# A change to a kernel

A Trainium2 kernel in raw Bass. Each change is traced through the code before it is run; then its result is given, and at the end why.

## The inputs

From the reference program:

~~~python
kernel_name = 'mk_conv_attn_hybrid_d2_conv_nhwc512_r2_f02397'
~~~

The reference program's inputs, by name, type and shape:

~~~text
x: float32 [8, 56, 56, 256]
L0_conv_W_u: float32 [512, 256]
L0_conv_b_u: float32 [512]
L0_conv_W_v: float32 [512, 256]
L0_conv_b_v: float32 [512]
L0_conv_W_o: float32 [256, 512]
L0_conv_b_o: float32 [256]
L0_conv_rpe_in_w: float32 [256, 2]
L0_conv_rpe_in_b: float32 [256]
L0_conv_rpe_h_w: float32 [3, 256, 256]
L0_conv_rpe_h_b: float32 [3, 256]
L0_conv_rpe_out_w: float32 [512, 256]
L0_conv_rpe_out_b: float32 [512]
L1_attn_W_qkv: float32 [768, 256]
L1_attn_W_proj: float32 [256, 256]
L1_attn_b_proj: float32 [256]
L1_ffn_fc1_w: float32 [1024, 256]
L1_ffn_fc1_b: float32 [1024]
L1_ffn_fc2_w: float32 [128, 1024]
L1_ffn_fc2_b: float32 [128]
~~~

## The kernel

This version passes the check below. Parts that the changes do not touch are left out, as marked.

~~~python
from contextlib import ExitStack
import numpy as np
import concourse.bass as bass
from concourse import mybir
F32 = mybir.dt.float32
ACT = mybir.ActivationFunctionType
ALU = mybir.AluOpType
AX = mybir.AxisListType
BATCH, SIDE, CH = 8, 56, 256
TOKENS = SIDE * SIDE
WIDE = 512
POINTS = 2 * SIDE
# ... lines 13 to 16 left out
HALVES = CH // 128
CHUNK_ROWS = 8
CHUNK = CHUNK_ROWS * SIDE
CHUNKS = TOKENS // CHUNK
TILE = 2 * SIDE
TILES = CHUNK // TILE
# ... lines 23 to 25 left out
HEAD = 32
HIDDEN = 1024
V_SCALE = float((HEAD ** -0.5) * CH // 8)
RMS_EPS = 1e-08
GN_EPS = 1e-05
ATT_EPS = 1e-06
# ... lines 32 to 34 left out
def shape_constants():
# ... lines 36 to 46 left out
    c["col_fwd"] = np.stack([np.concatenate([np.cos(w), np.sin(w)], 0), np.concatenate([-np.sin(w), np.cos(w)], 0)], 1)
    w = angles(tap, full)
    c["col_taps"] = np.stack([np.cos(w), np.sin(w), -np.sin(w)], 1)
    w = angles(full, pos)
    c["col_inv"] = np.stack([np.concatenate([np.cos(w), np.sin(w)], 1), np.concatenate([-np.sin(w), np.cos(w)], 1)], 1) / POINTS
    w = angles(freq, pos)
    weight = np.where((freq == 0) | (freq == SIDE), 1.0, 2.0)[:, None] / POINTS
    edge = np.where((freq == 0) | (freq == SIDE), 0.0, 1.0)[:, None]
    c["row_inv"] = np.concatenate([weight * np.cos(w), -weight * edge * np.sin(w)], 0)
    c["ident"] = np.eye(128)
    c["ones"] = np.ones((128, 128))
# ... lines 58 to 63 stand in the diff
    c["pair_down"] = pair.reshape(HALVES, 128, 128).transpose(1, 0, 2)
    c["pair_up"] = pair.T
    c["pair_tok"] = np.kron(np.eye(SIDE), np.ones((2, 1)))
    at = np.linspace(0.0, 1.0, CH, dtype=np.float32) * np.float32(CH // 2 - 1)
    lo = np.clip(np.floor(at).astype(np.int32), 0, CH // 2 - 2)
    frac = at - lo.astype(np.float32)
    interp = np.zeros((CH, CH // 2), np.float32)
    interp[np.arange(CH), lo] += np.float32(1.0) - frac
    interp[np.arange(CH), lo + 1] += frac
    c["interp"] = interp.reshape(HALVES, 128, 128).transpose(1, 0, 2)
# ... lines 74 to 76 left out
class Tools:
# ... lines 78 to 86 left out
    def sb(self, name, shape):
        return self.phase.enter_context(self.nc.sbuf_tensor(f"{self.tag}_{name}", shape, F32))
    def ps(self, name, shape):
        return self.phase.enter_context(self.nc.psum_tensor(f"{self.tag}_{name}_ps", shape, F32))
    def sem(self, name):
        self.semaphores.append(self.nc.alloc_semaphore(name=f"{self.tag}_{name}"))
        return self.semaphores[-1]
def kernel_rows_phase(nc, d):
    with Tools(nc, "kr") as T:
# ... lines 96 to 114 left out
        consts_in, squared, rectified, rooted, eps_added, inverted, normed = (
            T.sem(n) for n in ("consts_in", "squared", "rectified", "rooted", "eps_added", "inverted", "normed"))
# ... lines 117 to 239 left out
def columns_phase(nc, d):
    with Tools(nc, "co") as T:
# ... lines 242 to 251 left out
        v_ps = [T.ps(f"v{i}", [128, 2 * WIDE]) for i in range(2)]
# ... lines 253 to 255 left out
        consts_in, taps_loaded, taps_mm, spec_ready, fwd_mm, multiplied, combined, inv_mm, y_ready = (T.sem(n) for n in names)
# ... lines 257 to 281 left out
                def step(k, more):
                    if more:
                        sp.wait_ge(taps_mm, k + 1)
                        load_taps(sp, k + 1)
                    for pair in range(PAIRS):
                        if more:
                            sp.wait_ge(fwd_mm, k * BATCH + 2 * pair + 2)
                            load_v(sp, k + 1, pair)
                        sp.wait_ge(y_ready, k * BATCH + 2 * pair + 2)
                        store_y(sp, k, pair)
# ... lines 292 to 346 left out
                def step(k, i, more):
                    for b in range(BATCH):
                        if b == BATCH // 2 and more:
                            spectrum(k + 1, 1 - i)
                        act.wait_ge(inv_mm, k * BATCH + b + 1)
                        if b % 2 == 0:
                            act.wait_ge(y_stored[b // 2], k * 32)
                        nc.scalar.activation(y_out[:, b, :], y_ps[b % 2][:2 * SIDE, :], ACT.Copy).then_inc(y_ready, 1)
# ... lines 355 to 361 left out
                def step(k, i):
                    dve.wait_ge(spec_ready, k + 1)
                    for b in range(BATCH):
                        dve.wait_ge(fwd_mm, k * BATCH + b + 1)
                        dve.wait_ge(combined, k * BATCH + max(b - 1, 0))
                        nc.vector.tensor_tensor(direct[b % 2][:], v_ps[b % 2][:POINTS, :], spec[i][:, :2 * WIDE], ALU.mult)
                        nc.vector.tensor_tensor(cross[b % 2][:], v_ps[b % 2][:POINTS, :], spec[i][:, WIDE:],
                                                ALU.mult).then_inc(multiplied, 1)
# ... lines 370 to 375 left out
                def step(k):
                    for b in range(BATCH):
                        pool.wait_ge(multiplied, k * BATCH + b + 1)
                        pool.wait_ge(inv_mm, k * BATCH + max(b - 1, 0))
                        nc.gpsimd.tensor_tensor(prod[b % 2][:, :WIDE], direct[b % 2][:, :WIDE], direct[b % 2][:, WIDE:], ALU.subtract)
                        nc.gpsimd.tensor_tensor(prod[b % 2][:, WIDE:], cross[b % 2][:, :WIDE], cross[b % 2][:, WIDE:],
                                                ALU.add).then_inc(combined, 1)
# ... lines 383 to 386 left out
def stats_phase(nc, d):
    with Tools(nc, "st") as T:
        ident, group_mean = T.sb("ident", [128, 128]), T.sb("group_mean", [128, 128])
# ... lines 390 to 397 left out
        consts_in, transposed, measured, chain, group_mm, rooted, row_mm, rows_made, rows_stored = (
            T.sem(n) for n in ("consts_in", "transposed", "measured", "chain", "group_mm", "rooted", "row_mm",
                               "rows_made", "rows_stored"))
        seen = T.sem("seen")
        x_loaded = [T.sem(f"x_loaded{i}") for i in range(CHUNKS)]
        LINKS = 8
        with nc.Block() as block:
# ... lines 405 to 415 left out
            def _(pe):
                pe.wait_ge(consts_in, 32)
                with pe.Fori(0, BATCH) as b:
# ... lines 419 to 432 left out
                    for i, col in enumerate((scale, shift)):
                        for h in range(HALVES):
                            at = (i * HALVES + h) * 128
# ... lines 436 to 477 left out
def project_phase(nc, d):
    with Tools(nc, "pr") as T:
        w_v = T.sb("w_v", [128, HALVES, WIDE])
        v_bias = T.sb("v_bias", [TILE, WIDE])
        ident = T.sb("ident", [128, 128])
# ... lines 483 to 494 left out
        v_ps = [T.ps(f"v{i}", [128, 512]) for i in range(2)]
# ... lines 496 to 500 left out
        loaded = [T.sem(f"loaded{u}") for u in range(2)]
# ... lines 502 to 675 left out
def mix_phase(nc, d):
    with Tools(nc, "mx") as T:
# ... lines 678 to 682 left out
        ident = T.sb("ident", [128, 128])
# ... lines 684 to 692 left out
        t1 = [T.sb(f"t1{u}", [TILE, TILES, CH]) for u in range(2)]
# ... lines 694 to 697 left out
        n1_t = [T.sb(f"n1_t{u}", [128, HALVES, CHUNK]) for u in range(2)]
        BLOCKS = WIDE // 128
# ... lines 700 to 721 left out
        with nc.Block() as block:
# ... lines 723 to 795 left out
                def step(before, now, after):
                    if after:
                        gate_mm(*after, range(0, 2))
                    if before:
                        transpose_norm(*before)
                    if after:
                        gate_mm(*after, range(2, BLOCKS))
                    output_mm(*now)
                    if after:
                        inverse_rows(*after)
# ... lines 806 to 836 left out
                def step(before, now, after):
                    if after:
                        gates(*after, range(0, 2))
                    if before:
                        take_norm(*before)
                    if after:
                        gates(*after, range(2, BLOCKS))
                    if before:
                        store_norm(*before)
                    roots(*now)
# ... lines 847 to 854 left out
            def _(dve):
                def mixes(s, u):
# ... lines 857 to 859 left out
                    for c in range(BLOCKS):
                        dve.wait_ge(y_mm, g * BLOCKS + c + 1)
                        nc.vector.tensor_tensor(mixed[u][:, c, :], gate[u][:, c, :], y_ps[c][:, :CHUNK],
                                                ALU.mult).then_inc(mixed_ready, 1)
                def take_norm(s, u):
# ... lines 865 to 867 left out
                    nc.vector.tensor_copy(n1_t[u][:, 1, :], o_ps[1][:, :CHUNK]).then_inc(nt1_ready, 1)
                def residual_norm(s, u):
# ... lines 870 to 872 left out
                    for pair in range(TILES // 2):
                        dve.wait_ge(o_mm, 2 * g + pair + 1)
                        nc.vector.tensor_tensor(t1[u][:, 2 * pair:2 * pair + 2, :],
                                                o_ps[pair][:TILE, :].rearrange("p (t c) -> p t c", t=2),
                                                resid[u][:, 2 * pair:2 * pair + 2, :], ALU.add).then_inc(t1_ready, 1)
# ... lines 878 to 887 left out
                    nc.vector.tensor_scalar(var[u][:], moments[u][:, :, 1], LN_EPS, None, ALU.add).then_inc(var_ready, 1)
                def normalise(s, u):
                    g = 2 * s + u
                    dve.wait_ge(rooted, g + 1)
                    nc.vector.reciprocal(inv[u][:], root[u][:]).then_inc(inverted, 1)
                    dve.wait_ge(inverted, g + 1)
                    nc.vector.scalar_tensor_tensor(out=shift[u][:], in0=moments[u][:, :, 0], scalar=-1.0, in1=inv[u][:],
                                                   op0=ALU.mult, op1=ALU.mult).then_inc(shift_ready, 1)
# ... lines 896 to 901 left out
                def step(before, now, after):
                    if before:
                        take_norm(*before)
                    residual_norm(*now)
                    if after:
                        mixes(*after)
                    normalise(*now)
                mixes(0, 0)
                all_steps(dve, step)
                take_norm(PAIRS - 1, 1)
def attention_phase(nc, d):
    with Tools(nc, "at") as T:
# ... lines 914 to 982 stand in the diff
                        pool.wait_ge(t1_loaded[j % 2], (b * PER_SLOT[j % 2] + j // 2 + 1) * 16)
                        nc.gpsimd.tensor_tensor(t1[j % 2][:], t1[j % 2][:], p_bias[:].unsqueeze(1).to_broadcast([TILE, TILES, CH]),
                                                ALU.add).then_inc(t1_biased, 1)
            @block.tensor
# ... lines 987 to 1207 stand in the diff
        PAIRS_T = CHUNK // 2
        fc1_raw = T.sb("fc1_raw", [128, HALVES, HIDDEN])
        interp = T.sb("interp", [128, HALVES, 128])
        fc1 = T.sb("fc1", [128, HIDDEN])
        fc1_bias = T.sb("fc1_bias", [128, NB])
        fc2 = T.sb("fc2", [128, NB, 128])
        fc2_bias = T.sb("fc2_bias", [128, 1])
        pair_tok = T.sb("pair_tok", [TILE, SIDE])
        pair_down = T.sb("pair_down", [128, HALVES, 128])
        pair_up = T.sb("pair_up", [128, CH])
        t2 = [T.sb(f"t2{u}", [TILE, TILES, CH]) for u in range(2)]
# ... lines 1219 to 1232 left out
        (consts_in, fc1_mm, fc1_ready, measured, aggregated, var_ready, rooted, inverted, shift_ready, n2_ready, base_ready,
         pairs_mm, pairs_ready, low_mm, low_ready, hid_mm, hid_ready, new_mm, change_ready, up_mm, out_ready) = (
            T.sem(n) for n in ("consts_in", "fc1_mm", "fc1_ready", "measured", "aggregated", "var_ready", "rooted", "inverted",
                               "shift_ready", "n2_ready", "base_ready", "pairs_mm", "pairs_ready", "low_mm", "low_ready",
                               "hid_mm", "hid_ready", "new_mm", "change_ready", "up_mm", "out_ready"))
        loaded, stored = ([T.sem(f"{n}{u}") for u in range(2)] for n in ("loaded", "stored"))
        seen = T.sem("seen")
# ... lines 1240 to 1249 left out
        with nc.Block() as block:
            @block.sync
            def _(sp):
                for tile, name in loads:
                    sp.dma_start(tile[:], d[name]).then_inc(consts_in, 16)
# ... lines 1255 to 1258 left out
                        sp.dma_start(t2[u][:], d["t2_tiles"][s * 2 + u]).then_inc(loaded[u], 16)
# ... lines 1260 to 1420 left out
def program(nc, d):
    def scratch(name, shape):
# ... lines 1423 to 1431 left out
    scratch("t2_tiles", (chunks, TILE, TILES, CH))
# ... lines 1433 to 1468 left out
~~~

## The check

Each version is built for the chip and then run in the instruction-level simulator with its race detector on. The run must end, and the outputs must be finite and agree with the reference within bounds. A version can fail by a data race, a semaphore race, a deadlock, NaN or inf, wrong values, a read of memory that it has not written, or a refusal by the build. The simulator fills memory that was never written with NaN and refuses most reads of bytes that still belong to an earlier tile. The race detector takes semaphore waits and drains, with what follows from them, as order. Queue order serves between TensorE's matmuls and transposes, except in the row-tile case below; on another engine it does not order a compute instruction's write after an earlier compute instruction's read, whatever the distance. It also counts as data races, when nothing orders them, two engines on one PSUM bank and 32-partition quadrant, reads included; two matmuls from different row tiles of one tiling mode into one bank and quadrant; and two Pool instructions in which different Q7 cores both read or both write the same 16 partitions, the cores being counted from each operand's start partition. A wait on an engine's compute instruction covers its earlier compute instructions. Most reads of SBUF or PSUM bytes last written under another tensor's name are refused, padding included.

## Change 1, to the kernel above

~~~diff
--- before.py
+++ after.py
@@ -58,6 +58,12 @@
     c["mean_ch"] = np.full((128, 128), 1.0 / CH)
     c["group_mean"] = np.kron(np.eye(16), np.full((8, 8), 1.0 / 8))
     c["same_head"] = np.kron(np.eye(128 // HEAD), np.ones((HEAD, HEAD)))
+    heads = np.kron(np.eye(128 // HEAD), np.ones((1, HEAD)))
+    blocks = np.stack([np.kron(np.eye(4)[x][:, None], heads) for x in range(4)], 0)
+    c["row_head"] = np.tile(blocks, (1, CHUNKS, 1)).transpose(2, 0, 1)
+    spread = np.stack([np.kron(np.eye(CHUNKS)[j][:, None], blocks[x]) for j in range(CHUNKS) for x in range(4)], 1)
+    c["spread"] = spread
+    c["z_rows"] = spread.reshape(-1, CHUNKS, 4, 128).sum(1)[:, 2:]
     p, q = np.meshgrid(np.arange(TAPS_PAD) - (SIDE - 1), tap, indexing="ij")
     c["coords"] = np.stack([p.ravel(), q.ravel()], 0)
     pair = np.kron(np.eye(CH // 2), np.ones((2, 1))) * 0.5
@@ -914,69 +920,83 @@
         NT = CHUNKS * TILES
         HB = 128 // HEAD
         BLOCKS = 4
+        SETS = BLOCKS * HB
+        COMPACT = CHUNKS * SETS
+        AHEAD = COMPACT - SETS
+        STRIDE = 2 * COMPACT - SETS
         w_qkv = T.sb("w_qkv", [128, HALVES, 3 * CH])
         w_proj = T.sb("w_proj", [128, HALVES, CH])
         p_bias = T.sb("p_bias", [TILE, CH])
         ident = T.sb("ident", [128, 128])
         same_head = T.sb("same_head", [128, 128])
-        ones = T.sb("ones", [128, 128])
+        row_head = T.sb("row_head", [128, BLOCKS, COMPACT])
+        spread = T.sb("spread", [COMPACT, CHUNKS * BLOCKS, 128])
+        z_rows = T.sb("z_rows", [COMPACT, HALVES, 128])
         n_t = [T.sb(f"n_t{i}", [128, HALVES, CHUNK]) for i in range(2)]
-        qk = T.sb("qk", [TILE, NT, 2 * CH])
+        qk_t = T.sb("qk_t", [128, BLOCKS, TOKENS])
+        k = T.sb("k", [TILE, NT, CH])
         v = T.sb("v", [TILE, NT, CH])
-        qk_t = T.sb("qk_t", [128, BLOCKS, TOKENS])
-        part = T.sb("part", [128, BLOCKS, CHUNKS])
+        part, part2 = (T.sb(n, [128, BLOCKS, CHUNKS]) for n in ("part", "part2"))
         total, total_eps, total2, total2_eps = (T.sb(n, [128, BLOCKS]) for n in ("total", "total_eps", "total2", "total2_eps"))
-        sel, sel2, weighted = (T.sb(n, [128, BLOCKS, HB]) for n in ("sel", "sel2", "weighted"))
-        const, const2 = T.sb("const", [TILE, BLOCKS * HB]), T.sb("const2", [TILE, BLOCKS * HB])
-        flow = T.sb("flow", [TILE, NT, BLOCKS * HB])
-        inv_flow = T.sb("inv_flow", [TILE, NT, BLOCKS * HB])
-        kept = T.sb("kept", [TILE, NT, BLOCKS * HB])
-        clipped, source = T.sb("clipped", [TILE, NT, 2 * HB]), T.sb("source", [TILE, NT, 2 * HB])
-        alloc, factor = T.sb("alloc", [TILE, NT, 2 * HB]), T.sb("factor", [TILE, NT, 2 * HB])
-        z, z_inv = T.sb("z", [128, 2 * HB]), T.sb("z_inv", [128, 2 * HB])
-        kv_scale, kv = T.sb("kv_scale", [128, HALVES, 128]), T.sb("kv", [128, HALVES, 128])
-        upd = [T.sb(f"upd{i}", [TILE, CH]) for i in range(2)]
-        upd_t = [T.sb(f"upd_t{i}", [128, HALVES, TILE]) for i in range(2)]
+        sel = T.sb("sel", [128, AHEAD + BLOCKS * (STRIDE + HB)])
+        const, const2 = T.sb("const", [COMPACT, 1]), T.sb("const2", [COMPACT, 1])
+        flow, inv_flow, kept, clipped, alloc, factor, source = (T.sb(n, [COMPACT, CHUNK]) for n in (
+            "flow", "inv_flow", "kept", "clipped", "alloc", "factor", "source"))
+        source_tok = T.sb("source_tok", [TILE, TILES, COMPACT])
+        scratch = T.sb("scratch", [128, CHUNK])
+        z_part, z_inv, z_factor = T.sb("z_part", [COMPACT, 1]), T.sb("z_inv", [128, HALVES]), T.sb("z_factor", [128, HALVES])
+        kv = T.sb("kv", [128, HALVES, 128])
+        fb = [T.sb(f"fb{i}", [128, CHUNK]) for i in range(2)]
+        upd_t = [T.sb(f"upd_t{i}", [128, HALVES, CHUNK]) for i in range(2)]
         t1 = [T.sb(f"t1{i}", [TILE, TILES, CH]) for i in range(2)]
         t2 = [T.sb(f"t2{i}", [TILE, TILES, CH]) for i in range(2)]
         bank = [T.ps(f"bank{i}", [128, 512]) for i in range(8)]
-        qk_ps, v_ps, turn_ps = bank[0:2], bank[2:4], bank[4:8]
-        flow_ps, const_ps, sums_ps, kept_ps, const2_ps, z_ps = bank[0], bank[1], bank[2], bank[3], bank[4], bank[5]
-        kv_ps = bank[6:8]
-        upd_ps, updt_ps, proj_ps = bank[0:2], bank[2:4], bank[4:6]
-        (consts_in, qk_mm, v_mm, qk_ready, v_ready, turned, odd_out, even_out, summed, link, flow_mm, sums_mm, kept_mm, z_mm,
-         alloc_ready, source_ready, v_scaled, kv_mm, upd_mm, upd_ready, updt_mm, updt_ready, proj_mm, t1_biased, t2_ready) = (
-            T.sem(n) for n in (
-                "consts_in", "qk_mm", "v_mm", "qk_ready", "v_ready", "turned", "odd_out", "even_out", "summed", "link", "flow_mm",
-                "sums_mm", "kept_mm", "z_mm", "alloc_ready", "source_ready", "v_scaled", "kv_mm", "upd_mm", "upd_ready", "updt_mm",
-                "updt_ready", "proj_mm", "t1_biased", "t2_ready"))
+        qt_ps, flow_ps, kept_ps, sum_ps, kt_ps = bank[0:2], bank[2], bank[3], bank[4:6], bank[6:8]
+        turn_ps, z_ps, kv_ps = bank[0], bank[1], bank[2:4]
+        fb_ps, upd_ps, proj_ps = bank[0:2], bank[4:6], bank[6:8]
+        CONST = CHUNK
+        (consts_in, cleared, qt_mm, qt_ready, kt_mm, k_ready, v_ready, const_mm, flow_mm, spread_mm, sum_ready, kept_mm, link,
+         alloc_ready, source_ready, turn_mm, turned, z_mm, v_scaled, kv_mm, fb_mm, fb_ready, upd_mm, upd_ready, proj_mm,
+         t1_biased, t2_ready) = (T.sem(n) for n in (
+             "consts_in", "cleared", "qt_mm", "qt_ready", "kt_mm", "k_ready", "v_ready", "const_mm", "flow_mm", "spread_mm",
+             "sum_ready", "kept_mm", "link", "alloc_ready", "source_ready", "turn_mm", "turned", "z_mm", "v_scaled", "kv_mm",
+             "fb_mm", "fb_ready", "upd_mm", "upd_ready", "proj_mm", "t1_biased", "t2_ready"))
         n_loaded, t1_loaded, t2_stored = ([T.sem(f"{n}{i}") for i in range(2)] for n in ("n_loaded", "t1_loaded", "t2_stored"))
+        QT, UPDS, SUMS = CHUNKS * BLOCKS, CHUNKS * HALVES, CHUNKS * TILES // 2
         PER_SLOT = [(CHUNKS + 1) // 2, CHUNKS // 2]
-        LINKS = 18
         ALL_LINKS = {name: i + 1 for i, name in enumerate((
-            "total", "total_eps", "sel", "const", "flow", "inv_flow", "weighted", "total2", "total2_eps", "sel2", "const2",
-            "kept", "clipped", "factor", "z", "z_inv", "kv_scale", "kv"))}
+            "total", "total_eps", "sel", "const", "flow", "inv_flow", "total2", "total2_eps", "sel2", "const2",
+            "kept", "clipped", "factor", "z_inv", "z_factor", "kv"))}
+        LINKS = len(ALL_LINKS)
         loads = [(w_qkv, "w_qkv"), (w_proj, "w_proj"), (p_bias, "p_bias"), (ident, "ident"), (same_head, "same_head"),
-                 (ones, "ones")]
+                 (row_head, "row_head"), (spread, "spread"), (z_rows, "z_rows")]
         head_mask = same_head[:, 0:128:HEAD]
         def wait_link(eng, b, name):
             eng.wait_ge(link, b * LINKS + ALL_LINKS[name])
-        def slot_free(b, j, per=1):
-            return (b * CHUNKS + max(j - 1, 0)) * per
+        def window(x, j):
+            at = AHEAD + x * STRIDE - j * SETS
+            return sel[:, at:at + COMPACT]
+        sel_heads = sel[:, AHEAD:].rearrange("p (x w) -> p x w", x=BLOCKS)[:, :, :HB]
         with nc.Block() as block:
             @block.sync
             def _(sp):
                 for tile, name in loads:
                     sp.dma_start(tile[:], d[name]).then_inc(consts_in, 16)
                 with sp.Fori(0, BATCH) as b:
+                    for i in range(2 * CHUNKS):
+                        if i < 2:
+                            sp.wait_ge(kt_mm, b * NT)
+                        elif i < CHUNKS + 2:
+                            sp.wait_ge(qt_mm, b * QT + (i - 1) * BLOCKS)
+                        else:
+                            sp.wait_ge(kt_mm, b * NT + (i - CHUNKS - 1) * TILES)
+                        sp.dma_start(n_t[i % 2][:], d["n1_t"][b * CHUNKS + i % CHUNKS]).then_inc(n_loaded[i % 2], 16)
                     for j in range(CHUNKS):
-                        sp.wait_ge(v_mm, slot_free(b, j, TILES))
-                        sp.dma_start(n_t[j % 2][:], d["n1_t"][b * CHUNKS + j]).then_inc(n_loaded[j % 2], 16)
-                    for j in range(CHUNKS):
-                        sp.wait_ge(t2_ready, slot_free(b, j, TILES))
+                        sp.wait_ge(t2_ready, b * SUMS + max(j - 1, 0) * TILES // 2)
                         sp.dma_start(t1[j % 2][:], d["t1_tiles"][b * CHUNKS + j]).then_inc(t1_loaded[j % 2], 16)
             @block.gpsimd
             def _(pool):
+                nc.gpsimd.memset(sel[:], 0.0).then_inc(cleared, 1)
                 pool.wait_ge(consts_in, 16 * len(loads))
                 with pool.Fori(0, BATCH) as b:
                     for j in range(CHUNKS):
@@ -987,221 +1007,259 @@
             def _(pe):
                 pe.wait_ge(consts_in, 16 * len(loads))
                 with pe.Fori(0, BATCH) as b:
-                    def turn(j):
-                        pe.wait_ge(qk_ready, (b * CHUNKS + j + 1) * TILES)
-                        pe.wait_ge(odd_out, (b * CHUNKS + j) * 2)
-                        pe.wait_ge(even_out, (b * CHUNKS + j) * 2)
-                        if j == 0:
-                            pe.wait_ge(t2_ready, b * NT)
+                    def loaded(i):
+                        pe.wait_ge(n_loaded[i % 2], (b * CHUNKS + i // 2 + 1) * 16)
+                    def project_t(j):
+                        loaded(j)
                         for x in range(BLOCKS):
-                            for t in range(TILES):
-                                last = nc.tensor.transpose(turn_ps[x][:, t * TILE:(t + 1) * TILE],
-                                                           qk[:, j * TILES + t, x * 128:(x + 1) * 128], ident[:TILE, :TILE])
-                            last.then_inc(turned, 1)
-                    pe.wait_ge(upd_ready, b * NT)
-                    pe.wait_ge(updt_ready, b * NT)
-                    for j in range(CHUNKS):
-                        pe.wait_ge(n_loaded[j % 2], (b * PER_SLOT[j % 2] + j // 2 + 1) * 16)
-                        for t in range(TILES):
-                            n = j * TILES + t
-                            lhs = [n_t[j % 2][:, h, t * TILE:(t + 1) * TILE] for h in range(HALVES)]
-                            pe.wait_ge(qk_ready, b * NT + max(n - 1, 0))
+                            n = BLOCKS * j + x
+                            if n >= 2:
+                                pe.wait_ge(qt_ready, b * QT + n - 1)
+                            else:
+                                pe.wait_ge(qt_ready, b * QT)
+                                pe.wait_ge(fb_ready, b * UPDS)
                             for h in range(HALVES):
-                                last = nc.tensor.matmul(qk_ps[n % 2][:TILE, :], lhs[h], w_qkv[:, h, :2 * CH],
-                                                        start=h == 0, stop=h == HALVES - 1)
-                            last.then_inc(qk_mm, 1)
+                                last = nc.tensor.matmul(qt_ps[n % 2][:, :CHUNK], w_qkv[:, h, x * 128:(x + 1) * 128],
+                                                        n_t[j % 2][:, h, :], start=h == 0, stop=h == HALVES - 1)
+                            last.then_inc(qt_mm, 1)
+                    def project(j):
+                        i = CHUNKS + j
+                        loaded(i)
+                        for n in range(j * TILES, (j + 1) * TILES):
+                            t = n % TILES
+                            pe.wait_ge(k_ready, b * NT + max(n - 1, 0))
                             pe.wait_ge(v_ready, b * NT + max(n - 1, 0))
                             for h in range(HALVES):
-                                last = nc.tensor.matmul(v_ps[n % 2][:TILE, :CH], lhs[h], w_qkv[:, h, 2 * CH:],
-                                                        start=h == 0, stop=h == HALVES - 1)
-                            last.then_inc(v_mm, 1)
-                            if t == 0 and j:
-                                turn(j - 1)
-                    turn(CHUNKS - 1)
-                    def head_sums(selection, const_bank, out_bank, done):
+                                last = nc.tensor.matmul(kt_ps[n % 2][:TILE, :], n_t[i % 2][:, h, t * TILE:(t + 1) * TILE],
+                                                        w_qkv[:, h, CH:], start=h == 0, stop=h == HALVES - 1)
+                            last.then_inc(kt_mm, 1)
+                    def head_sums(sums, out_bank, done):
                         for x in range(BLOCKS):
-                            nc.tensor.matmul(const_bank[:TILE, x * HB:(x + 1) * HB], ones[:, :TILE],
-                                             selection[:, (x + 2) % BLOCKS, :], start=True, stop=True)
-                        for t in range(NT):
+                            y = (x + 2) % BLOCKS
+                            last = nc.tensor.matmul(out_bank[:COMPACT, CONST:CONST + 1], row_head[:, x, :], sums[:, y:y + 1],
+                                                    start=x == 0, stop=x == BLOCKS - 1)
+                        last.then_inc(const_mm, 1)
+                        for j in range(CHUNKS):
                             for x in range(BLOCKS):
-                                last = nc.tensor.matmul(out_bank[:TILE, (t * BLOCKS + x) * HB:(t * BLOCKS + x + 1) * HB],
-                                                        qk_t[:, x, t * TILE:(t + 1) * TILE], selection[:, (x + 2) % BLOCKS, :],
-                                                        start=True, stop=True)
+                                last = nc.tensor.matmul(out_bank[:COMPACT, :CHUNK], window(x, j),
+                                                        qk_t[:, x, j * CHUNK:(j + 1) * CHUNK],
+                                                        start=j == 0 and x == 0, stop=j == CHUNKS - 1 and x == BLOCKS - 1)
                         last.then_inc(done, 1)
+                    for j in range(CHUNKS):
+                        project_t(j)
+                    pe.wait_ge(t2_ready, b * SUMS)
+                    project(0)
+                    project(1)
                     wait_link(pe, b, "sel")
-                    pe.wait_ge(qk_ready, (b + 1) * NT)
+                    head_sums(total_eps, flow_ps, flow_mm)
+                    project(2)
+                    wait_link(pe, b, "inv_flow")
+                    for n in range(QT):
+                        pe.wait_ge(sum_ready, b * QT + max(n - 1, 0))
+                        nc.tensor.matmul(sum_ps[n % 2][:, :CHUNK], spread[:, n, :], inv_flow[:],
+                                         start=True, stop=True).then_inc(spread_mm, 1)
+                    project(3)
+                    wait_link(pe, b, "sel2")
+                    head_sums(total2_eps, kept_ps, kept_mm)
+                    project(4)
+                    project(5)
+                    pe.wait_ge(source_ready, b + 1)
+                    for t in range(TILES):
+                        last = nc.tensor.transpose(turn_ps[:TILE, t * COMPACT:(t + 1) * COMPACT],
+                                                   source[:, t * TILE:(t + 1) * TILE], ident[:COMPACT, :COMPACT])
+                    last.then_inc(turn_mm, 1)
+                    for h in range(HALVES):
+                        last = nc.tensor.matmul(z_ps[:, h:h + 1], z_rows[:, h, :], z_part[:], start=True, stop=True)
+                    last.then_inc(z_mm, 1)
+                    project(6)
+                    for h in range(HALVES):
+                        for n in range(NT):
+                            if h == 0 and n % TILES == 0:
+                                pe.wait_ge(v_scaled, b * CHUNKS + n // TILES + 1)
+                            last = nc.tensor.matmul(kv_ps[h][:, :128], k[:, n, h * 128:(h + 1) * 128],
+                                                    v[:, n, h * 128:(h + 1) * 128], start=n == 0, stop=n == NT - 1)
+                        last.then_inc(kv_mm, 1)
+                    def update(j):
+                        for h in range(HALVES):
+                            n = HALVES * j + h
+                            if n >= 2:
+                                pe.wait_ge(fb_ready, b * UPDS + n - 1)
+                            nc.tensor.matmul(fb_ps[n % 2][:, :CHUNK], spread[:, BLOCKS * j + h, :], factor[:],
+                                             start=True, stop=True).then_inc(fb_mm, 1)
+                        for h in range(HALVES):
+                            n = HALVES * j + h
+                            if n == 0:
+                                wait_link(pe, b, "kv")
+                            if n >= 2:
+                                pe.wait_ge(upd_ready, b * UPDS + n - 1)
+                            nc.tensor.matmul(upd_ps[n % 2][:, :CHUNK], kv[:, h, :], qk_t[:, h, j * CHUNK:(j + 1) * CHUNK],
+                                             start=True, stop=True).then_inc(upd_mm, 1)
+                    def output(j):
+                        pe.wait_ge(upd_ready, b * UPDS + HALVES * (j + 1))
+                        for pair in range(TILES // 2):
+                            n = j * TILES // 2 + pair
+                            if n >= 2:
+                                pe.wait_ge(t2_ready, b * SUMS + n - 1)
+                            for t in (2 * pair, 2 * pair + 1):
+                                for h in range(HALVES):
+                                    last = nc.tensor.matmul(proj_ps[n % 2][:TILE, (t % 2) * CH:(t % 2 + 1) * CH],
+                                                            upd_t[j % 2][:, h, t * TILE:(t + 1) * TILE], w_proj[:, h, :],
+                                                            start=h == 0, stop=h == HALVES - 1)
+                            last.then_inc(proj_mm, 1)
+                    wait_link(pe, b, "factor")
+                    pe.wait_ge(turned, b + 1)
+                    wait_link(pe, b, "z_inv")
                     pe.wait_ge(v_ready, (b + 1) * NT)
-                    head_sums(sel, const_ps, flow_ps, flow_mm)
-                    wait_link(pe, b, "inv_flow")
-                    for x in range(BLOCKS):
-                        for t in range(NT):
-                            last = nc.tensor.matmul(sums_ps[:, x * HB:(x + 1) * HB], qk[:, t, x * 128:(x + 1) * 128],
-                                                    inv_flow[:, t, x * HB:(x + 1) * HB], start=t == 0, stop=t == NT - 1)
-                    last.then_inc(sums_mm, 1)
-                    wait_link(pe, b, "sel2")
-                    head_sums(sel2, const2_ps, kept_ps, kept_mm)
-                    pe.wait_ge(source_ready, b + 1)
-                    nc.tensor.matmul(z_ps[:, :NT * 2 * HB], ones[:TILE, :], source[:].rearrange("p t h -> p (t h)"),
-                                     start=True, stop=True).then_inc(z_mm, 1)
+                    pe.wait_ge(k_ready, (b + 1) * NT)
                     for j in range(CHUNKS):
-                        pe.wait_ge(v_scaled, b * CHUNKS + j + 1)
-                        for t in range(j * TILES, (j + 1) * TILES):
-                            for h in range(HALVES):
-                                last = nc.tensor.matmul(kv_ps[h][:, :128], qk[:, t, (2 + h) * 128:(3 + h) * 128],
-                                                        v[:, t, h * 128:(h + 1) * 128], start=t == 0, stop=t == NT - 1)
-                    last.then_inc(kv_mm, 1)
-                    wait_link(pe, b, "kv")
-                    for n in range(NT + 2):
-                        if n < NT:
-                            pe.wait_ge(upd_ready, b * NT + max(n - 1, 0))
-                            for h in range(HALVES):
-                                last = nc.tensor.matmul(upd_ps[n % 2][:TILE, h * 128:(h + 1) * 128],
-                                                        qk_t[:, h, n * TILE:(n + 1) * TILE], kv[:, h, :], start=True, stop=True)
-                            last.then_inc(upd_mm, 1)
-                        if 1 <= n <= NT:
-                            pe.wait_ge(upd_ready, b * NT + n)
-                            pe.wait_ge(updt_ready, b * NT + max(n - 2, 0))
-                            for h in range(HALVES):
-                                last = nc.tensor.transpose(updt_ps[(n - 1) % 2][:, h * TILE:(h + 1) * TILE],
-                                                           upd[(n - 1) % 2][:, h * 128:(h + 1) * 128], ident[:TILE, :TILE])
-                            last.then_inc(updt_mm, 1)
-                        if n >= 2:
-                            pe.wait_ge(updt_ready, b * NT + n - 1)
-                            pe.wait_ge(t2_ready, b * NT + max(n - 3, 0))
-                            for h in range(HALVES):
-                                last = nc.tensor.matmul(proj_ps[n % 2][:TILE, :CH], upd_t[n % 2][:, h, :], w_proj[:, h, :],
-                                                        start=h == 0, stop=h == HALVES - 1)
-                            last.then_inc(proj_mm, 1)
+                        update(j)
+                        if j:
+                            output(j - 1)
+                    output(CHUNKS - 1)
             @block.scalar
             def _(act):
                 with act.Fori(0, BATCH) as b:
-                    def take_odd(j):
-                        for i, x in enumerate((1, 3)):
-                            act.wait_ge(turned, (b * CHUNKS + j) * BLOCKS + x + 1)
-                            nc.scalar.activation(qk_t[:, x, j * CHUNK:(j + 1) * CHUNK], turn_ps[x][:, :CHUNK], ACT.Copy,
-                                                 accum_out=part[:, x, j:j + 1]).then_inc(odd_out, 1)
-                    act.wait_ge(kv_mm, b)
-                    act.wait_ge(upd_mm, b * NT)
-                    for n in range(NT):
-                        j, t = divmod(n, TILES)
-                        act.wait_ge(qk_mm, b * NT + n + 1)
-                        nc.scalar.activation(qk[:, n, :], qk_ps[n % 2][:TILE, :], ACT.Sigmoid).then_inc(qk_ready, 1)
-                        if t == 0 and j:
-                            take_odd(j - 1)
-                    take_odd(CHUNKS - 1)
+                    def take_k(j):
+                        for n in range(j * TILES, (j + 1) * TILES):
+                            act.wait_ge(kt_mm, b * NT + n + 1)
+                            nc.scalar.activation(k[:, n, :], kt_ps[n % 2][:TILE, :CH], ACT.Sigmoid).then_inc(k_ready, 1)
+                    act.wait_ge(upd_mm, b * UPDS)
+                    act.wait_ge(kv_mm, b * HALVES)
+                    for n in range(QT):
+                        j, x = divmod(n, BLOCKS)
+                        act.wait_ge(qt_mm, b * QT + n + 1)
+                        nc.scalar.activation(qk_t[:, x, j * CHUNK:(j + 1) * CHUNK], qt_ps[n % 2][:, :CHUNK], ACT.Sigmoid,
+                                             accum_out=part[:, x, j:j + 1]).then_inc(qt_ready, 1)
+                    for j in range(4):
+                        take_k(j)
                     wait_link(act, b, "kept")
-                    nc.scalar.activation(alloc[:], kept[:, :, :2 * HB], ACT.Sigmoid).then_inc(alloc_ready, 1)
+                    nc.scalar.activation(alloc[:], kept[:], ACT.Sigmoid).then_inc(alloc_ready, 1)
                     wait_link(act, b, "clipped")
-                    nc.scalar.activation(source[:], clipped[:], ACT.Exp).then_inc(source_ready, 1)
-                    for n in range(NT):
-                        j = n // TILES
-                        act.wait_ge(updt_mm, b * NT + n + 1)
-                        act.wait_ge(proj_mm, b * NT + max(n - 1, 0))
-                        nc.scalar.activation(upd_t[n % 2][:], updt_ps[n % 2][:, :2 * TILE].rearrange("p (h t) -> p h t", h=2),
-                                             ACT.Copy).then_inc(updt_ready, 1)
-                        if n % TILES == 1 and j:
-                            act.wait_ge(t2_ready, b * NT + j * TILES)
-                            act.dma_start(d["t2_tiles"][b * CHUNKS + j - 1], t2[(j - 1) % 2][:]).then_inc(t2_stored[(j - 1) % 2], 16)
-                    act.wait_ge(t2_ready, (b + 1) * NT)
-                    act.dma_start(d["t2_tiles"][b * CHUNKS + CHUNKS - 1], t2[(CHUNKS - 1) % 2][:]
-                                  ).then_inc(t2_stored[(CHUNKS - 1) % 2], 16)
+                    nc.scalar.activation(source[:], clipped[:], ACT.Exp, accum_out=z_part[:]).then_inc(source_ready, 1)
+                    take_k(4)
+                    take_k(5)
+                    act.wait_ge(turn_mm, b + 1)
+                    nc.scalar.activation(source_tok[:].rearrange("p t r -> p (t r)"), turn_ps[:TILE, :TILES * COMPACT], ACT.Copy
+                                         ).then_inc(turned, 1)
+                    take_k(6)
+                    for n in range(UPDS):
+                        j = n // HALVES
+                        act.wait_ge(fb_mm, b * UPDS + n + 1)
+                        act.wait_ge(upd_ready, b * UPDS + max(n - 1, 0))
+                        nc.scalar.activation(fb[n % 2][:], fb_ps[n % 2][:, :CHUNK], ACT.Copy).then_inc(fb_ready, 1)
+                        if n % HALVES == 1 and j >= 2:
+                            act.wait_ge(t2_ready, b * SUMS + (j - 1) * TILES // 2)
+                            act.dma_start(d["t2_tiles"][b * CHUNKS + j - 2], t2[j % 2][:]).then_inc(t2_stored[j % 2], 16)
+                    for j in range(CHUNKS - 2, CHUNKS):
+                        act.wait_ge(t2_ready, b * SUMS + (j + 1) * TILES // 2)
+                        act.dma_start(d["t2_tiles"][b * CHUNKS + j], t2[j % 2][:]).then_inc(t2_stored[j % 2], 16)
                 for i in range(2):
                     act.wait_ge(t2_stored[i], 16 * BATCH * PER_SLOT[i])
             @block.vector
             def _(dve):
                 dve.wait_ge(consts_in, 16 * len(loads))
+                dve.wait_ge(cleared, 1)
                 with dve.Fori(0, BATCH) as b:
-                    def take_even(j):
-                        for i, x in enumerate((0, 2)):
-                            dve.wait_ge(turned, (b * CHUNKS + j) * BLOCKS + x + 1)
-                            nc.vector.reduce_sum(part[:, x, j:j + 1], turn_ps[x][:, :CHUNK], axis=AX.X).then_inc(summed, 1)
-                            nc.vector.tensor_copy(qk_t[:, x, j * CHUNK:(j + 1) * CHUNK], turn_ps[x][:, :CHUNK]).then_inc(even_out, 1)
+                    def take_v(j):
+                        for n in range(j * TILES, (j + 1) * TILES):
+                            dve.wait_ge(kt_mm, b * NT + n + 1)
+                            nc.vector.tensor_copy(v[:, n, :], kt_ps[n % 2][:TILE, CH:]).then_inc(v_ready, 1)
                     def step(name, instruction):
                         instruction.then_inc(link, 1)
-                    for n in range(NT):
-                        j, t = divmod(n, TILES)
-                        dve.wait_ge(v_mm, b * NT + n + 1)
-                        nc.vector.tensor_copy(v[:, n, :], v_ps[n % 2][:TILE, :CH]).then_inc(v_ready, 1)
-                        if t == 0 and j:
-                            take_even(j - 1)
-                    take_even(CHUNKS - 1)
-                    mask3 = head_mask.unsqueeze(1).to_broadcast([128, BLOCKS, HB])
-                    def per_block(x):
-                        return x[:].unsqueeze(2).to_broadcast([128, BLOCKS, HB])
-                    def per_token(x):
-                        return x[:].unsqueeze(1).to_broadcast([TILE, NT, BLOCKS * HB])
-                    dve.wait_ge(summed, (b + 1) * CHUNKS * 2)
-                    dve.wait_ge(odd_out, (b + 1) * CHUNKS * 2)
+                    mask3 = head_mask.unsqueeze(1).to_broadcast([128, 2, HB])
+                    def select(name, sums):
+                        for x in (0, 2):
+                            y = (x + 2) % BLOCKS
+                            last = nc.vector.tensor_tensor(sel_heads[:, x:x + 2, :], mask3,
+                                                           sums[:, y:y + 2].unsqueeze(2).to_broadcast([128, 2, HB]), ALU.mult)
+                        step(name, last)
+                    dve.wait_ge(qt_ready, (b + 1) * QT)
                     step("total", nc.vector.reduce_sum(total[:], part[:], axis=AX.X))
                     wait_link(dve, b, "total")
                     step("total_eps", nc.vector.tensor_scalar(total_eps[:], total[:], ATT_EPS, None, ALU.add))
                     wait_link(dve, b, "total_eps")
-                    step("sel", nc.vector.tensor_tensor(sel[:], mask3, per_block(total_eps), ALU.mult))
+                    select("sel", total_eps)
+                    take_v(0)
+                    take_v(1)
+                    dve.wait_ge(const_mm, 2 * b + 1)
                     dve.wait_ge(flow_mm, b + 1)
-                    step("const", nc.vector.tensor_scalar(const[:], const_ps[:TILE, :BLOCKS * HB], ATT_EPS, ATT_EPS, ALU.mult, ALU.add))
+                    step("const", nc.vector.tensor_scalar(const[:], flow_ps[:COMPACT, CONST:CONST + 1], ATT_EPS, ATT_EPS,
+                                                          ALU.mult, ALU.add))
                     wait_link(dve, b, "const")
-                    step("flow", nc.vector.tensor_tensor(flow[:], flow_ps[:TILE, :NT * BLOCKS * HB].rearrange(
-                        "p (t x) -> p t x", t=NT), per_token(const), ALU.add))
+                    step("flow", nc.vector.tensor_scalar(flow[:], flow_ps[:COMPACT, :CHUNK], const[:, 0:1], None, ALU.add))
                     wait_link(dve, b, "flow")
                     step("inv_flow", nc.vector.reciprocal(inv_flow[:], flow[:]))
-                    dve.wait_ge(sums_mm, b + 1)
-                    step("weighted", nc.vector.tensor_tensor(weighted[:], sums_ps[:, :BLOCKS * HB].rearrange(
-                        "p (x h) -> p x h", x=BLOCKS), mask3, ALU.mult))
-                    wait_link(dve, b, "weighted")
-                    step("total2", nc.vector.reduce_sum(total2[:], weighted[:], axis=AX.X))
+                    take_v(2)
+                    for n in range(QT):
+                        j, x = divmod(n, BLOCKS)
+                        dve.wait_ge(spread_mm, b * QT + n + 1)
+                        dve.wait_ge(sum_ready, b * QT + n)
+                        nc.vector.scalar_tensor_tensor(out=scratch[:], in0=sum_ps[n % 2][:, :CHUNK], scalar=1.0,
+                                                       in1=qk_t[:, x, j * CHUNK:(j + 1) * CHUNK], op0=ALU.mult, op1=ALU.mult,
+                                                       accum_out=part2[:, x, j:j + 1]).then_inc(sum_ready, 1)
+                    dve.wait_ge(sum_ready, (b + 1) * QT)
+                    step("total2", nc.vector.reduce_sum(total2[:], part2[:], axis=AX.X))
                     wait_link(dve, b, "total2")
                     step("total2_eps", nc.vector.tensor_scalar(total2_eps[:], total2[:], ATT_EPS, None, ALU.add))
                     wait_link(dve, b, "total2_eps")
-                    step("sel2", nc.vector.tensor_tensor(sel2[:], mask3, per_block(total2_eps), ALU.mult))
+                    select("sel2", total2_eps)
+                    take_v(3)
+                    dve.wait_ge(const_mm, 2 * b + 2)
                     dve.wait_ge(kept_mm, b + 1)
-                    step("const2", nc.vector.tensor_scalar(const2[:], const2_ps[:TILE, :BLOCKS * HB], ATT_EPS, ATT_EPS,
+                    step("const2", nc.vector.tensor_scalar(const2[:], kept_ps[:COMPACT, CONST:CONST + 1], ATT_EPS, ATT_EPS,
                                                            ALU.mult, ALU.add))
                     wait_link(dve, b, "const2")
-                    step("kept", nc.vector.tensor_tensor(kept[:], kept_ps[:TILE, :NT * BLOCKS * HB].rearrange(
-                        "p (t x) -> p t x", t=NT), per_token(const2), ALU.add))
+                    step("kept", nc.vector.tensor_scalar(kept[:], kept_ps[:COMPACT, :CHUNK], const2[:, 0:1], None, ALU.add))
                     wait_link(dve, b, "kept")
-                    step("clipped", nc.vector.tensor_scalar(clipped[:], kept[:, :, 2 * HB:], 1.0, -1.0, ALU.min, ALU.max))
+                    step("clipped", nc.vector.tensor_scalar(clipped[:], kept[:], 1.0, -1.0, ALU.min, ALU.max))
+                    take_v(4)
+                    take_v(5)
                     dve.wait_ge(alloc_ready, b + 1)
-                    step("factor", nc.vector.tensor_tensor(factor[:], inv_flow[:, :, :2 * HB], alloc[:], ALU.mult))
-                    dve.wait_ge(source_ready, b + 1)
+                    step("factor", nc.vector.tensor_tensor(factor[:], inv_flow[:], alloc[:], ALU.mult))
+                    def scale_v(j):
+                        dve.wait_ge(v_ready, b * NT + (j + 1) * TILES)
+                        for t in range(TILES):
+                            heads = v[:, j * TILES + t, :].rearrange("p (h c) -> p h c", c=HEAD)
+                            each = source_tok[:, t, j * SETS + 2 * HB:(j + 1) * SETS].unsqueeze(2).to_broadcast([TILE, 2 * HB, HEAD])
+                            last = nc.vector.tensor_tensor(heads, heads, each, ALU.mult)
+                        last.then_inc(v_scaled, 1)
+                    dve.wait_ge(turned, b + 1)
+                    take_v(6)
                     for j in range(CHUNKS):
-                        tiles = slice(j * TILES, (j + 1) * TILES)
-                        heads = v[:, tiles, :].rearrange("p t (h c) -> p (t h) c", c=HEAD)
-                        each = source[:, tiles, :].rearrange("p t h -> p (t h)").unsqueeze(2).to_broadcast([TILE, TILES * 2 * HB, HEAD])
-                        nc.vector.tensor_tensor(heads, heads, each, ALU.mult).then_inc(v_scaled, 1)
+                        scale_v(j)
                     dve.wait_ge(z_mm, b + 1)
-                    step("z", nc.vector.reduce_sum(z[:], z_ps[:, :NT * 2 * HB].rearrange("p (t h) -> p h t", t=NT), axis=AX.X))
-                    wait_link(dve, b, "z")
-                    step("z_inv", nc.vector.reciprocal(z_inv[:], z[:]))
+                    step("z_inv", nc.vector.reciprocal(z_inv[:], z_ps[:, :HALVES]))
                     wait_link(dve, b, "z_inv")
+                    step("z_factor", nc.vector.tensor_scalar(z_factor[:], z_inv[:], TOKENS / V_SCALE, None, ALU.mult))
+                    wait_link(dve, b, "z_factor")
                     for h in range(HALVES):
-                        last = nc.vector.scalar_tensor_tensor(
-                            out=kv_scale[:, h, :].rearrange("p (a c) -> p a c", c=HEAD),
-                            in0=z_inv[:, h * HB:(h + 1) * HB].unsqueeze(2).to_broadcast([128, HB, HEAD]), scalar=TOKENS / V_SCALE,
-                            in1=same_head[:].rearrange("p (a c) -> p a c", c=HEAD), op0=ALU.mult, op1=ALU.mult)
-                    step("kv_scale", last)
-                    wait_link(dve, b, "kv_scale")
-                    dve.wait_ge(kv_mm, b + 1)
-                    for h in range(HALVES):
-                        last = nc.vector.tensor_tensor(kv[:, h, :], kv_ps[h][:, :128], kv_scale[:, h, :], ALU.mult)
+                        dve.wait_ge(kv_mm, b * HALVES + h + 1)
+                        last = nc.vector.scalar_tensor_tensor(out=kv[:, h, :], in0=kv_ps[h][:, :128], scalar=z_factor[:, h:h + 1],
+                                                              in1=same_head[:], op0=ALU.mult, op1=ALU.mult)
                     step("kv", last)
-                    for n in range(NT + 2):
-                        if n < NT:
-                            dve.wait_ge(upd_mm, b * NT + n + 1)
-                            dve.wait_ge(updt_mm, b * NT + max(n - 1, 0))
-                            nc.vector.tensor_tensor(upd[n % 2][:].rearrange("p (h c) -> p h c", c=HEAD),
-                                                    upd_ps[n % 2][:TILE, :CH].rearrange("p (h c) -> p h c", c=HEAD),
-                                                    factor[:, n, :].unsqueeze(2).to_broadcast([TILE, 2 * HB, HEAD]),
-                                                    ALU.mult).then_inc(upd_ready, 1)
-                        if n >= 2:
-                            m = n - 2
-                            j, t = divmod(m, TILES)
-                            if t == 0:
-                                dve.wait_ge(t1_biased, b * CHUNKS + j + 1)
-                                dve.wait_ge(t2_stored[j % 2], (b * PER_SLOT[j % 2] + j // 2) * 16)
-                            dve.wait_ge(proj_mm, b * NT + m + 1)
-                            nc.vector.tensor_tensor(t2[j % 2][:, t, :], proj_ps[m % 2][:TILE, :CH], t1[j % 2][:, t, :],
-                                                    ALU.add).then_inc(t2_ready, 1)
+                    def take_update(j):
+                        for h in range(HALVES):
+                            n = HALVES * j + h
+                            dve.wait_ge(upd_mm, b * UPDS + n + 1)
+                            dve.wait_ge(fb_ready, b * UPDS + n + 1)
+                            if j >= 2:
+                                dve.wait_ge(proj_mm, b * SUMS + (j - 1) * TILES // 2)
+                            nc.vector.tensor_tensor(upd_t[j % 2][:, h, :], upd_ps[n % 2][:, :CHUNK], fb[n % 2][:], ALU.mult
+                                                    ).then_inc(upd_ready, 1)
+                    def add_residual(j):
+                        dve.wait_ge(t1_biased, b * CHUNKS + j + 1)
+                        dve.wait_ge(t2_stored[j % 2], (b * PER_SLOT[j % 2] + j // 2) * 16)
+                        for pair in range(TILES // 2):
+                            n = j * TILES // 2 + pair
+                            dve.wait_ge(proj_mm, b * SUMS + n + 1)
+                            nc.vector.tensor_tensor(t2[j % 2][:, 2 * pair:2 * pair + 2, :],
+                                                    proj_ps[n % 2][:TILE, :].rearrange("p (t c) -> p t c", t=2),
+                                                    t1[j % 2][:, 2 * pair:2 * pair + 2, :], ALU.add).then_inc(t2_ready, 1)
+                    for j in range(CHUNKS):
+                        take_update(j)
+                        if j:
+                            add_residual(j - 1)
+                    add_residual(CHUNKS - 1)
 def ffn_phase(nc, d):
     with Tools(nc, "ff") as T:
         NB = HIDDEN // 128
~~~

### Trace

1. The diff, hunk by hunk.
 - Constants: adds "row_head", "spread" and "z_rows".
 - Allocation: drops `ones`, `qk`, `upd` and others; adds `sel` [128, 944], seven [112, 448] rows, `source_tok`, `fb`. All eight PSUM banks are reassigned, with `kt_ps = bank[6:8]` holding k and v side by side. Semaphores are renamed and LINKS becomes 15 or so, by `len(ALL_LINKS)`.
 - Sync: `n_t` is loaded 14 times a batch. Pool: a memset of `sel` with `cleared`.
 - Tensor: `project_t`, `project`, `head_sums`, spread, turn, z, kv, `update`, `output`.
 - Scalar: `take_k`, accumulating sigmoids, `fb` copies, stores.
 - Vector: `take_v`, `select`, row-wise flow, `part2`, `scale_v`, `take_update`, `add_residual`.

2. Constants. CHUNKS = 7, HB = 4, SETS = 16, COMPACT = 112. `heads` is (4, 128) and `blocks` is (4, 16, 128). `row_head` is (128, 4, 112), `spread` (112, 28, 128) with index 4j+x, and `z_rows` (112, 2, 128) for x = 2, 3. Each agrees with its tile. How the dictionary reaches `d` is left out.

3. SBUF, bytes per partition. Weights, masks and new constants come to 27392; `n_t` 7168; `qk_t` 50176; `k` and `v` 57344; small columns about 320; `sel` 3776; seven rows 12544; `source_tok` and `scratch` 3584; `kv` 1024; `fb` 3584; `upd_t` 7168; `t1` and `t2` 16384. The total is about 190500, against about 208 KiB (212992). It fits.

4. Does `window` pick up a neighbour's heads? Block x stores its heads at 96+212x. The window starts at 96+208x-16j, so they land at column 4x+16j, at most 12+96+3 = 111. Block x+1 lands at 212 or beyond, and block x-1 at -104 or below. The lowest start is 0 and the highest end 832 of 944. The rest is zero from the memset, and `dve.wait_ge(cleared, 1)` orders that before the heads are written. The placement is right.

5. `head_sums`. Four column matmuls accumulate into column 448, and their group is closed before 28 matmuls accumulate columns 0..447. The second `start` clears the bits of the bank but not its data, as the Trainium skill's PSUM page states, so the constant survives. The Vector side waits for both `const_mm` and `flow_mm` before reading bank 2, so no read meets the later matmuls.

6. `n_t` slots. Load i = 2 waits for `qt_mm` 4, which is chunk 0 done; i = 8 waits for 28; i = 9 waits for `kt_mm` 4, which is load 7 consumed; i = 13 waits for 20. The next batch's first two wait for all 28 kt groups. `loaded(i)` wants 7b + i//2 + 1 loads of the slot, which matches 7 loads per slot. No early overwrite.

7. `project(j)` and its two readers. The matmul is
 `nc.tensor.matmul(kt_ps[n % 2][:TILE, :], ..., w_qkv[:, h, CH:], ...)`, output [112, 512] fp32, which is exactly one 2 KiB bank. At n = 0 it is bank 6, and `last.then_inc(kt_mm, 1)` brings `kt_mm` to 1.
 Scalar: `act.wait_ge(kt_mm, b * NT + n + 1)`, then an activation reads `kt_ps[n % 2][:TILE, :CH]`.
 Vector: `dve.wait_ge(kt_mm, b * NT + n + 1)`, then `tensor_copy(v[:, n, :], kt_ps[n % 2][:TILE, CH:])`.
 Are those two reads kept apart? They use columns 0..255 and 256..511, but the same bank 6 and the same partitions 0..111. Both are released by `kt_mm` = 1.

8. Search for an order between them. `take_k` contains no wait on `v_ready` or another Vector count. `take_v` contains no wait on `k_ready`. Only the tensor queue waits on both, through `pe.wait_ge(k_ready, b * NT + max(n - 1, 0))` and the `v_ready` line, and that protects the next overwrite of the bank, not one reader from the other. Before n = 0 the Vector queue passes `qt_ready` 28, then `total`, `total_eps` and `sel`; the Scalar queue finishes its sigmoids and goes straight to `take_k(0)`. Neither side's n = 0 read is a predecessor of the other's.
 For n = 1 and a middle n = 8 the pair is again released by one count: `take_v(2)` comes after `inv_flow`, which needs no `k_ready`, and `take_k(2)` waits only for `kt_mm` 9. Some later pairs may be apart in time, but nothing forces that for n = 0. The PSUM page says that Scalar read against Vector read on one bank and quadrant raises the collision even at disjoint columns, and the check counts reads. The removed code put its two results in `qk_ps` and `v_ps`, separate banks. The suspicion stands.

9. Remaining bank reuse. Banks 0/1: batch start waits for `fb_ready`; the `fb` matmuls come after `turned` and the `z_inv` link. Banks 2/3: kv starts after `v_scaled`, later than the reads of flow and kept; the reader of `kv_ps[0]` meets the tensor engine only in bank 3. Banks 4/5: `sum_ready` gates the alternation, and the `kv` link follows all its readers. Banks 6/7 pass to `proj_ps` after `k_ready` and `v_ready` reach (b+1)·28. Against the tensor engine all are ordered.

10. Does the run reach step 7 without hanging? `project(0)` and `project(1)` need only `take_k` and `take_v`, which follow `select("sel", ...)`; that depends on `qt_ready`. Later, `project(2)` precedes the spread matmuls and `take_v(2)` precedes their use; `project(3)` precedes the `sel2` wait and `take_v(3)` follows `sel2`. `project(4..6)` pair with the reads after `clipped` and `turned`. In the tail, `output(1)` wants `t2_ready` 1, given by `add_residual(0)` after `take_update(1)`. No cycle appears.

11. Operands. Each Vector instruction has at most one PSUM tensor input; Pool touches SBUF only; all start partitions are 0. `accum_out` on `scalar_tensor_tensor` is assumed to add; the Trainium skill does not say which operation this builder picks, and it would matter only for values.

12. Weighing. The arithmetic, slots and space close. The unordered Scalar and Vector reads of bank 6 in the first batch rest on printed lines and hold on every schedule, since no semaphore joins them. The forecast is a data race reported as a PSUM bank conflict at the first k and v evacuation.

Verdict before the run: it fails with a data race (chance of passing: 5 in 100).

### Result

The version failed with a data race.

~~~text
PsumBankConflict: PSUM bank conflict (core 0): Activation READ(at_bank6_ps) and the earlier DVE READ(at_bank6_ps) both use PSUM bank 6, partitions 0-31, and nothing orders them: the earlier instruction is DVE instruction #3853 and engine Activation is only synchronized with DVE instructions through #3848.
Prior Instruction I-5029 : DVE TensorCopy wait:S[at_kt_mm]>=R[DVE_tmp_5026] out=[dt.float32@at_v_set:[[7168, 112], [1, 256]]] in=[dt.float32@at_bank6_ps_set+256:[[512, 112], [1, 256]]]  update:S[at_v_ready]++1
Current Instruction I-4799 : ACT Activation wait:S[at_kt_mm]>=R[Activation_tmp_4686] out=[dt.float32@at_k_set:[[7168, 112], [1, 256]]] in=[dt.float32@at_bank6_ps_set:[[512, 112], [1, 256]], 0, 1, 0] func=ActivationFunctionType.Sigmoid  update:S[at_k_ready]++1
~~~

## Trying a fix

Steps 7 and 8 found it: the message pairs DVE TensorCopy I-5029 (#3853) with Activation I-4799 on `at_bank6_ps`, Activation being synchronized only through DVE #3848. One reader must wait for the other; `take_v` waiting on `k_ready` supplies that for both `kt_ps` banks.

~~~diff
--- before.py
+++ after.py
@@ -1164,4 +1164,5 @@
                         for n in range(j * TILES, (j + 1) * TILES):
                             dve.wait_ge(kt_mm, b * NT + n + 1)
+                            dve.wait_ge(k_ready, b * NT + n + 1)
                             nc.vector.tensor_copy(v[:, n, :], kt_ps[n % 2][:TILE, CH:]).then_inc(v_ready, 1)
                     def step(name, instruction):
~~~

Each Vector read now follows the Scalar read of its bank, and the tensor queue's `v_ready` wait keeps the next refill behind both. The same order covers `k` tiles 26 and 27, which the kv matmuls read behind `v_scaled` alone. No cycle appears: `take_k(4)` needs only `clipped`, made before `take_v(4)`, and `take_k(6)` follows `turned`. The remaining risk is a hidden value fault, chiefly the operation behind the Vector `accum_out`. Chance of passing: 83 in 100.

The patched version passed the check.

The pass confirms that one added wait clears the bank conflict, with no deadlock or value fault behind it; the patched version was not run on a chip. The patch cures the fault and keeps the shared bank; no v read can now run before or beside its paired k read. A `v_ready` wait in `take_k` would order the banks too, but not `k` tiles 26 and 27. "needs only `clipped`": `take_k(4)` also waits on `kt_mm`.

## Why change 1 failed

The Trainium skill's PSUM page gives the rule: overlapping Scalar and Vector reads of one bank and quadrant collide on trn2 even at disjoint columns, with an error and mostly wrong data. Before the change `qk_ps` and `v_ps` were separate banks with their own `qk_mm` and `v_mm`. A chip run of the failing version would be harmed whenever the two reads overlap (not run).

The trace in hindsight. The forecast was right, and steps 7 and 8 decided it.

Step 1 is false in "LINKS becomes 15 or so": `ALL_LINKS` has 16 names, so LINKS is 16; nothing later used the number. Step 4 is off in "-104 or below": that is the first head's column, and the fourth reaches -101, still outside the window. Step 8 is false in saying that `inv_flow` "needs no `k_ready`": it needs `flow_mm`, which the tensor queue raises only after `project(1)` has waited for `k_ready` up to 6; the k read of n = 8 still stays unordered. Step 10 is false in placing all of `take_k` after `select("sel", ...)`: `take_v` follows it, while the first two reads of `take_k(0)` follow the Scalar sigmoids and not `select`; its "need only" also leaves out the `n_loaded` counts that `loaded(i)` waits for. Its finding of no cycle stands.

The trace also missed an order in SBUF. `project(6)` last waits for `k_ready` 26, which covers `k` tiles 0 to 25, and `v_scaled` did not cover the last two before the patch. No run showed this alone.

The pass of the patched version supports the PSUM orders of step 9 and the assumption in step 11 that `accum_out` adds. Step 2 left the route of the constants into `d` to unprinted lines, and the pass settles that as well.

To carry over. When a change lets two engines touch one PSUM bank and 32-partition quadrant, reads included, check that waits, direct or through a third engine, order the two accesses; disjoint columns and a guarded overwrite do not.
